# Fused GAT and GIN residual-norm kernel in raw Bass: gain computation and its ordering in the Vector stream between the first layer norm and the GIN stage

A Trainium2 kernel in raw Bass, reviewed for correctness before it was run.

## The reference

~~~python
import numpy as np
import jax
import jax.numpy as jnp
def _softmax(x, axis=-1):
    return jax.nn.softmax(x, axis=axis)
def _gelu(x):
    return jax.nn.gelu(x, approximate=True)
def _silu(x):
    return jax.nn.silu(x)
def _sigmoid(x):
    return jax.nn.sigmoid(x)
def _layernorm(x, axis=-1, eps=1e-05):
    m = jnp.mean(x, axis=axis, keepdims=True)
    v = jnp.var(x, axis=axis, keepdims=True)
    return (x - m) / jnp.sqrt(v + eps)
def _scatter_add(tgt, idx, src, axis=0):
    return tgt.at[idx].add(src)
def _segment_sum(src, seg, n):
    return jax.ops.segment_sum(src, seg, n)
kernel_name = 'mk_adj_resnorm_d2_adj_r2_29b0ca'
def setup_inputs(seed: int=0):
    np.random.seed(seed)
    _w = jnp.asarray
    def _rec_inputs():
        import jax
        import jax.numpy as jnp
        _gk = jax.random.key(seed)
        x = -0.000929 + 1 * jax.random.normal(jax.random.fold_in(_gk, 1), (4096, 128), jnp.float32)
        _a = jax.random.bernoulli(jax.random.fold_in(_gk, 2), 0.000488281, (4096, 4096))
        _a = jnp.logical_or(_a, jnp.swapaxes(_a, -1, -2))
        _a = jnp.logical_or(_a, jnp.eye(4096, dtype=bool))
        _af = _a.astype(jnp.float32)
        adj = _af
        return (x, adj)
    x, adj = _rec_inputs()
    def _L0_gnn_setup():
        import jax, jax.numpy as jnp
        import numpy as np
        N = 2048
        IN_F = 128
        OUT_F = 128
        H = 4
        FH = OUT_F // H
        ALPHA = 0.2
        DENSITY = 0.01
        key = jax.random.key(seed)
        k1, k2, k3, k4 = jax.random.split(key, 4)
        h = jax.random.normal(k1, (N, IN_F), dtype=jnp.float32)
        adj = (jax.random.uniform(k2, (N, N)) < DENSITY).astype(jnp.float32)
        adj = adj.at[jnp.arange(N), jnp.arange(N)].set(1.0)
        W = jax.random.normal(k3, (IN_F, H * FH), dtype=jnp.float32) / np.sqrt(IN_F)
        a = jax.random.normal(k4, (H, 2 * FH), dtype=jnp.float32) * 0.1
        return {'h': h, 'adj': adj, 'W': W, 'a': a}
    _L0_gnn_all = _L0_gnn_setup()
    _L0_gnn_in = {k: v for k, v in _L0_gnn_all.items() if k in ('W', 'a')}
    del _L0_gnn_all
    def _L1_gnn_setup():
        import jax, jax.numpy as jnp
        import numpy as np
        N = 4096
        D = 128
        L = 3
        def _cxin_conv(x, a, eps, W, b):
            ax = a @ x
            h = ax + (1.0 + eps[0]) * ax
            for i in range(L):
                h = jax.nn.relu(h @ W[i].T + b[i])
            return h
        key = jax.random.key(seed)
        ks = jax.random.split(key, 8)
        s = 1.0 / np.sqrt(D)
        return {'x1': jax.random.normal(ks[0], (N, D), jnp.float32), 'x2': jax.random.normal(ks[1], (N, D), jnp.float32), 'G1': jax.random.uniform(ks[2], (N, N), jnp.float32), 'G2': jax.random.uniform(ks[3], (N, N), jnp.float32), 'eps1': jnp.zeros((1,), jnp.float32), 'eps2': jnp.zeros((1,), jnp.float32), 'W1': jax.random.normal(ks[4], (L, D, D), jnp.float32) * s, 'b1': jnp.zeros((L, D), jnp.float32), 'W2': jax.random.normal(ks[5], (L, D, D), jnp.float32) * s, 'b2': jnp.zeros((L, D), jnp.float32), 'Wm': jax.random.normal(ks[6], (D, 2 * D), jnp.float32) * (1.0 / np.sqrt(2 * D)), 'bm': jnp.zeros((D,), jnp.float32)}
    _L1_gnn_all = _L1_gnn_setup()
    _L1_gnn_in = {k: v for k, v in _L1_gnn_all.items() if k in ('x2', 'eps1', 'eps2', 'W1', 'b1', 'W2', 'b2', 'Wm', 'bm')}
    del _L1_gnn_all
    return {'x': x, 'adj': adj, 'L0_gnn_W': _L0_gnn_in['W'], 'L0_gnn_a': _L0_gnn_in['a'], 'L1_gnn_x2': _L1_gnn_in['x2'], 'L1_gnn_eps1': _L1_gnn_in['eps1'], 'L1_gnn_eps2': _L1_gnn_in['eps2'], 'L1_gnn_W1': _L1_gnn_in['W1'], 'L1_gnn_b1': _L1_gnn_in['b1'], 'L1_gnn_W2': _L1_gnn_in['W2'], 'L1_gnn_b2': _L1_gnn_in['b2'], 'L1_gnn_Wm': _L1_gnn_in['Wm'], 'L1_gnn_bm': _L1_gnn_in['bm']}
def reference(x, adj, L0_gnn_W, L0_gnn_a, L1_gnn_x2, L1_gnn_eps1, L1_gnn_eps2, L1_gnn_W1, L1_gnn_b1, L1_gnn_W2, L1_gnn_b2, L1_gnn_Wm, L1_gnn_bm):
    import jax
    import jax.numpy as jnp
    def _L0_gnn_ref(h, adj, W, a):
        import jax, jax.numpy as jnp
        import numpy as np
        N = 2048
        IN_F = 128
        OUT_F = 128
        H = 4
        FH = OUT_F // H
        ALPHA = 0.2
        DENSITY = 0.01
        n = h.shape[0]
        hp = (h @ W).reshape(n, H, FH)
        a_src, a_dst = (a[:, :FH], a[:, FH:])
        s = jnp.einsum('nhf,hf->hn', hp, a_src)
        d = jnp.einsum('nhf,hf->hn', hp, a_dst)
        e = jax.nn.leaky_relu(s[:, :, None] + d[:, None, :], ALPHA)
        e = jnp.where(adj[None, :, :] > 0, e, -jnp.inf)
        attn = jax.nn.softmax(e, axis=2)
        out = jnp.einsum('hij,jhf->ihf', attn, hp).reshape(n, H * FH)
        return jax.nn.elu(out)
    def _L1_gnn_ref(x1, x2, G1, G2, eps1, eps2, W1, b1, W2, b2, Wm, bm):
        import jax, jax.numpy as jnp
        import numpy as np
        N = 4096
        D = 128
        L = 3
        def _cxin_conv(x, a, eps, W, b):
            ax = a @ x
            h = ax + (1.0 + eps[0]) * ax
            for i in range(L):
                h = jax.nn.relu(h @ W[i].T + b[i])
            return h
        out1 = _cxin_conv(x1, G1, eps1, W1, b1)
        out2 = _cxin_conv(x2, G2, eps2, W2, b2)
        merged = jnp.concatenate((out1, out2), axis=1)
        return merged @ Wm.T + bm
    x = _layernorm(x + _L0_gnn_ref(x, adj, L0_gnn_W, L0_gnn_a), axis=-1)
    x = _layernorm(x + _L1_gnn_ref(x, L1_gnn_x2, adj, adj, L1_gnn_eps1, L1_gnn_eps2, L1_gnn_W1, L1_gnn_b1, L1_gnn_W2, L1_gnn_b2, L1_gnn_Wm, L1_gnn_bm), axis=-1)
    return x
_drawn_inputs = setup_inputs
def setup_inputs(seed=0):
    import zlib
    import numpy as np
    out = dict(_drawn_inputs(seed))
    spreads = {'L1_gnn_b1': (0.0, 0.1), 'L1_gnn_b2': (0.0, 0.1), 'L1_gnn_bm': (0.0, 0.1)}
    factors = {}
    for name, (base, spread) in spreads.items():
        noise = np.random.default_rng([zlib.crc32(name.encode()), seed]).standard_normal(out[name].shape)
        drawn = base * np.exp(spread * noise) if base else spread * noise
        out[name] = jnp.asarray(drawn.astype(out[name].dtype))
    for name, factor in factors.items():
        out[name] = (out[name] * factor).astype(out[name].dtype)
    return out
~~~

## The kernel before

This version failed with a data race:

~~~text
RaceCondition: Single-core race (core 0)
READ(gain) without proper synchronization with prior op WRITE(gain) which is DVE instruction #642, but this READ is only synchronized with DVE instructions through #641.
Prior Instruction I-5477 : DVE TensorScalarPtr out=[dt.float32@gain_set:[[2, 128], [1, 1]]] in=[dt.float32@eps_all_set:[[2, 128], [1, 1]], 2, 0.0009765625] op0=AluOpType.add reverse0=False op1=AluOpType.mult reverse1=False apply_transpose=False is_tensor_scalar_addr=False is_scalar_tensor_tensor=False is_tensor_tensor_scan=False negate_second_output=False 
Current Instruction I-4642 : ACT Activation wait:S[merged]>=R[Activation_tmp_4636] out=[dt.float32@s_all_set:[[4096, 128], [1, 512]]] in=[dt.float32@ps_set:[[4096, 128], [1, 512]], 0, dt.float32@gain_set:[[2, 128], [1, 1]], 0] func=ActivationFunctionType.Copy  update:S[hid_ready]++1
~~~

~~~python
from contextlib import ExitStack
import concourse.bass as bass
from concourse import mybir
F32 = mybir.dt.float32
F16 = mybir.dt.float16
F8 = mybir.dt.float8e4
U8 = mybir.dt.uint8
I32 = mybir.dt.int32
ALU = mybir.AluOpType
ACT = mybir.ActivationFunctionType
X = mybir.AxisListType.X
RMAX = bass.bass_isa.ReduceOp.max
P = 128
Q = 32
NB = P // Q
K = 4
FP8_ONE = 56.0
STEP_GAIN = 2.0 ** 60
SPLIT = 2.0 ** 11
HP_TOP = 2.0 ** 13
Y_GAIN = 2.0 ** 10
RING = 4
ACT_STEPS = 10
SLOPE = 0.2
LN_EPS = 1e-5
def gat_gin_resnorm_kernel(nc, x, adj, w, a, x2, eps1, eps2, w1, b1, w2, b2, wm, bm, out):
    N, F = x.shape
    H, FH = a.shape[0], a.shape[1] // 2
    NT = N // P
    NC = NT // K
    CH = K * P
    JB = N // NB
    G = FH + 1
    HB = 4 * G
    ACC = H * HB + H * 2 * G
    BANK0 = 3 * HB
    L = w1.shape[0]
    with ExitStack() as ctx:
        def sb(name, shape, dt):
            return ctx.enter_context(nc.sbuf_tensor(name, shape, dt))
        def sem(name):
            return ctx.enter_context(nc.semaphore(name))
        s_dram = nc.dram_tensor("s_rows", [H, N], F32).ap()
        xs = sb("xs", [P, NT, F], F32)
        gat = sb("gat", [P, NT, F], F32)
        hv = sb("hv", [P, NT, H, HB], F16)
        rows = sb("rows", [P, 2, NB, JB], F32)
        mask = sb("mask", [P, 2, NB * JB], U8)
        maskT = sb("maskT", [P, 2, NC, CH], I32)
        ring = sb("ring", [P, RING, H, CH], I32)
        s_all = sb("s_all", [P, 2, H, CH], F32)
        sums = sb("sums", [P, K, ACC], F32)
        ident = sb("ident", [P, P], F32)
        wext = sb("wext", [P, F + 2 * H], F32)
        ds = sb("ds", [P, NT, 2 * H], F32)
        dneg = sb("dneg", [P, NT, H], F32)
        dbig = sb("dbig", [P, NT, H], F32)
        uw = sb("uw", [P, 2, NT, H], F32)
        top = sb("top", [P, H + 1], F32)
        topall = sb("topall", [P, H + 1], F32)
        hscale = sb("hscale", [P, 1], F32)
        rden = sb("rden", [P, K, H], F32)
        x2top = sb("x2top", [P, 4], F32)
        wt = sb("wt", [P, 2 * L + 2, P], F32)
        bias = sb("bias", [P, 2 * L], F32)
        bm_all = sb("bm_all", [P, F], F32)
        gain = sb("gain", [P, 2], F32)
        eps_all = sb("eps_all", [P, 2], F32)
        mean = sb("mean", [P, NT], F32)
        var = sb("var", [P, NT], F32)
        std = sb("std", [P, NT], F32)
        rstd = sb("rstd", [P, NT], F32)
        ps = ctx.enter_context(nc.psum_tensor("ps", [P, 8, 512], F32))
        flat_ring = ring[:].rearrange("p r h i -> p (r h i)").bitcast(F32)
        xT = flat_ring[:, 0:N]
        wraw = flat_ring[:, N:N + (2 * L + 2) * P].rearrange("p (l n) -> p l n", n=P)
        t_a = flat_ring[:, 0:NT * F].rearrange("p (t f) -> p t f", f=F)
        t_b = flat_ring[:, NT * F:2 * NT * F].rearrange("p (t f) -> p t f", f=F)
        s_rows = s_all[:].rearrange("p r h i -> p (r h i)")[0:H, :]
        flat_sums = sums[:].rearrange("p t n -> p (t n)")
        part = flat_sums[:, 0:2 * NT * G].rearrange("p (r t g) -> p r t g", r=2, g=G)
        a_all = flat_sums[:, 2 * NT * G:2 * NT * G + H * 2 * FH].rearrange("p (h f) -> p h f", h=H)
        vz = flat_sums[:, ACC * K - 2 * NT * H:ACC * K].rearrange("p (q t h) -> p q t h", q=2, h=H)
        yx = hv[:].rearrange("p t h n -> p (t h n)")[:, 0:4 * NT * F].rearrange(
            "p (q t f) -> p q t f", q=4, f=F)
        hid = s_all[:].rearrange("p r h i -> p (r h) i")
        res = flat_sums[:, 0:3 * K * F].rearrange("p (r k f) -> p r k f", r=3, f=F)
        ring8 = ring[:].rearrange("p r h i -> p (r h i)").bitcast(U8).rearrange(
            "p (r h i k) -> p r h i k", r=RING, h=H, k=K)
        ringf8 = ring[:].rearrange("p r h i -> p (r h i)").bitcast(F8).rearrange(
            "p (r h i k) -> p r h i k", r=RING, h=H, k=K)
        maskTf8 = maskT[:].rearrange("p r c i -> p (r c i)").bitcast(F8).rearrange(
            "p (r c i k) -> p r c i k", r=2, c=NC, k=K)
        x_v = x.rearrange("(b c w k) f -> b w c (k f)", b=NB, c=NC, w=Q)
        x2_v = x2.rearrange("(b c w k) f -> b w c (k f)", b=NB, c=NC, w=Q)
        out_v = out.rearrange("(b c w k) f -> c b w (k f)", b=NB, c=NC, w=Q)
        adj_v = adj.rearrange("(B c w k) (b j) -> c k b w B j", B=NB, c=NC, w=Q, b=NB)
        s_v = s_dram.rearrange("h (c i) -> c h i", i=CH)
        x_landed = sem("x_landed")
        w_landed = sem("w_landed")
        gin_w_landed = sem("gin_w_landed")
        x2_landed = sem("x2_landed")
        adj_landed = [sem(f"adj_landed{r}") for r in range(2)]
        s_stored = sem("s_stored")
        s_landed = [sem(f"s_landed{r}") for r in range(2)]
        out_stored = sem("out_stored")
        ident_zero = sem("ident_zero")
        ident_ready = sem("ident_ready")
        topall_ready = sem("topall_ready")
        wext_ready = sem("wext_ready")
        pe_pro = sem("pe_pro")
        act_pro = sem("act_pro")
        dve_pro = sem("dve_pro")
        chain = sem("chain")
        vz_ready = sem("vz_ready")
        uw_ready = sem("uw_ready")
        exp_ready = sem("exp_ready")
        part_ready = sem("part_ready")
        first_ready = sem("first_ready")
        rest_ready = sem("rest_ready")
        second_ready = sem("second_ready")
        masked = sem("masked")
        turned = sem("turned")
        act_steps = sem("act_steps")
        dve_steps = sem("dve_steps")
        b_ready = sem("b_ready")
        b_used = sem("b_used")
        acc_done = sem("acc_done")
        act_evac = sem("act_evac")
        dve_evac = sem("dve_evac")
        g_chain = sem("g_chain")
        den_ready = sem("den_ready")
        rden_ready = sem("rden_ready")
        combined = sem("combined")
        neg_ready = sem("neg_ready")
        elu_exp = sem("elu_exp")
        cent_ready = sem("cent_ready")
        sq_ready = sem("sq_ready")
        var_ready = sem("var_ready")
        std_ready = sem("std_ready")
        y_ready = sem("y_ready")
        y_first = sem("y_first")
        y_second = sem("y_second")
        x2_top = sem("x2_top")
        x2_topall = sem("x2_topall")
        x2_scale = sem("x2_scale")
        x2_first = sem("x2_first")
        x2_second = sem("x2_second")
        gin_done = sem("gin_done")
        hid_ready = sem("hid_ready")
        mlp_done = sem("mlp_done")
        merged = sem("merged")
        sum_ready = sem("sum_ready")
        o_sq = sem("o_sq")
        o_var = sem("o_var")
        o_std = sem("o_std")
        o_ready = sem("o_ready")
        passed = sem("passed")
        def wait(eng, s, value):
            if not isinstance(value, int) or value > 0:
                eng.wait_ge(s, value)
        def wait_apart(eng, counts):
            for q, v in counts:
                wait(eng, q, v)
            eng.sem_inc(passed, 1)
        def attention_chunks(eng, chunk):
            chunk(0, 0)
            with eng.Fori(0, (NC - 2) // 2) as i:
                chunk(i * 2 + 1, 1)
                chunk(i * 2 + 2, 0)
            chunk(NC - 1, 1)
        steps = [(k, h) for k in range(K) for h in range(H)]
        act_share, dve_share = steps[:ACT_STEPS], steps[ACT_STEPS:]
        block = ctx.enter_context(nc.Block())
        @block.sync
        def _(sp):
            sp.dma_start(wext[:, 0:F], w).then_inc(w_landed, 16)
            sp.dma_start(a_all, a.partition_broadcast(P)).then_inc(w_landed, 16)
            for b in range(NB):
                sp.dma_start(xs[b * Q:(b + 1) * Q, :, :].rearrange("p (c k) f -> p c (k f)", k=K),
                             x_v[b]).then_inc(x_landed, 16)
            def load_chunk(n, c):
                for t in range(K):
                    wait(sp, masked, n * K + t - 1)
                    for b in range(NB):
                        sp.dma_start(rows[b * Q:(b + 1) * Q, t % 2, :, :],
                                     adj_v[c, t, b]).then_inc(adj_landed[t % 2], 16)
            for l in range(L):
                sp.dma_start(wraw[:, l, :], w1[l]).then_inc(gin_w_landed, 16)
                sp.dma_start(wraw[:, L + l, :], w2[l]).then_inc(gin_w_landed, 16)
            sp.dma_start(wraw[:, 2 * L:2 * L + 2, :],
                         wm.rearrange("o (q i) -> o q i", q=2)).then_inc(gin_w_landed, 16)
            with nc.allow_non_contiguous_dma("a bias per partition"):
                sp.dma_start(bias[:, 0:L], b1.rearrange("l f -> f l")).then_inc(gin_w_landed, 16)
                sp.dma_start(bias[:, L:2 * L], b2.rearrange("l f -> f l")).then_inc(gin_w_landed, 16)
            sp.dma_start(bm_all[:], bm.partition_broadcast(P)).then_inc(gin_w_landed, 16)
            sp.dma_start(eps_all[:, 0:1], eps1.partition_broadcast(P)).then_inc(gin_w_landed, 16)
            sp.dma_start(eps_all[:, 1:2], eps2.partition_broadcast(P)).then_inc(gin_w_landed, 16)
            load_chunk(0, 0)
            with sp.Fori(1, NC) as n:
                load_chunk(n, n)
            with sp.Fori(0, NC) as n:
                load_chunk(n + NC, n)
        @block.gpsimd
        def _(pool):
            pool.memset(ident[:], 0.0).then_inc(ident_zero, 1)
            pool.wait_ge(ident_zero, 1)
            pool.affine_select(out=ident[:], in_=ident[:], compare_op=ALU.not_equal, fill=1.0, base=0,
                               pattern=[[-1, P]], channel_multiplier=1).then_inc(ident_ready, 1)
            pool.wait_ge(dve_pro, NC + NC)
            pool.dma_start(s_dram, s_rows).then_inc(s_stored, 16)
            pool.wait_ge(dve_pro, NC + NC + 1)
            pool.partition_all_reduce(topall[:], top[:], P, RMAX).then_inc(topall_ready, 1)
            pool.wait_ge(s_stored, 16)
            for n in range(2):
                pool.dma_start(s_all[:, n, :, :], s_v[n].partition_broadcast(P)).then_inc(s_landed[n], 16)
            def load_s(n, par):
                pool.wait_ge(act_steps, (n - 1) * NC)
                pool.wait_ge(dve_steps, (n - 1) * NC)
                pool.dma_start(s_all[:, par, :, :],
                               s_v[n].partition_broadcast(P)).then_inc(s_landed[par], 16)
            def combine(n, last=False):
                o = sums[:].rearrange("p t n -> p t n")
                full = o[:, :, 0:H * HB].rearrange("p t (h q g) -> p t h q g", h=H, q=4)
                az = o[:, :, H * HB:ACC].rearrange("p t (h q g) -> p t h q g", h=H, q=2)
                base = n * 4
                pool.wait_ge(act_evac, n * K + K)
                pool.wait_ge(dve_evac, n * K + K)
                for t in range(K):
                    last = pool.tensor_tensor(full[:, t, :, 2:4, :], az[:, t, :, :, :],
                                              full[:, t, :, 2:4, :], ALU.subtract)
                last.then_inc(g_chain, 1)
                wait_apart(pool, [(g_chain, base + 1)])
                for t in range(K):
                    last = pool.tensor_scalar(full[:, t, :, 1:4:2, :], full[:, t, :, 1:4:2, :],
                                              1.0 / SPLIT, None, ALU.mult)
                last.then_inc(g_chain, 1)
                pool.wait_ge(g_chain, base + 2)
                for t in range(K):
                    last = pool.tensor_tensor(full[:, t, :, 0:4:2, :], full[:, t, :, 0:4:2, :],
                                              full[:, t, :, 1:4:2, :], ALU.add)
                last.then_inc(g_chain, 1)
                pool.wait_ge(g_chain, base + 3)
                for q in range(2):
                    last = pool.tensor_tensor(
                        full[:, :, :, 2 * q, :], full[:, :, :, 2 * q, :],
                        uw[:, q, bass.ds(n * K, K), :].unsqueeze(3).to_broadcast([P, K, H, G]), ALU.mult)
                last.then_inc(g_chain, 1)
                pool.wait_ge(g_chain, base + 4)
                pool.tensor_tensor(full[:, :, :, 0, :], full[:, :, :, 0, :], full[:, :, :, 2, :],
                                   ALU.add).then_inc(den_ready, 1)
                pool.wait_ge(den_ready, n + 1)
                pool.wait_ge(rden_ready, n + 1)
                pool.tensor_tensor(
                    gat[:, bass.ds(n * K, K), :].rearrange("p t (h g) -> p t h g", h=H),
                    full[:, :, :, 0, 0:FH],
                    rden[:].unsqueeze(3).to_broadcast([P, K, H, FH]), ALU.mult).then_inc(combined, 1)
            pool.wait_ge(uw_ready, 2)
            with pool.Fori(0, (NC - 2) // 2) as i:
                combine(i * 2)
                load_s(i * 2 + 2, 0)
                combine(i * 2 + 1)
                load_s(i * 2 + 3, 1)
            combine(NC - 2)
            combine(NC - 1)
            pool.wait_ge(b_used, NC * NC)
            for b in range(NB):
                pool.dma_start(t_b[b * Q:(b + 1) * Q, :, :].rearrange("p (c k) f -> p c (k f)", k=K),
                               x2_v[b]).then_inc(x2_landed, 16)
            pool.wait_ge(x2_top, 1)
            pool.partition_all_reduce(x2top[:, 1:2], x2top[:, 0:1], P, RMAX).then_inc(x2_topall, 1)
            with pool.Fori(0, NC) as n:
                pool.wait_ge(o_ready, n + 1)
                for b in range(NB):
                    pool.dma_start(out_v[n, b],
                                   res[b * Q:(b + 1) * Q, 2, :, :].rearrange("p k f -> p (k f)")
                                   ).then_inc(out_stored, 16)
                pool.wait_ge(out_stored, (n + 1) * 16 * NB)
        @block.tensor
        def _(pe):
            pe.wait_ge(ident_ready, 1)
            pe.wait_ge(x_landed, 16 * NB)
            for g in range(NC):
                for k in range(K):
                    last = pe.transpose(ps[:, g, k * P:(k + 1) * P], xs[:, g * K + k, :], ident[:])
                last.then_inc(pe_pro, 1)
            pe.wait_ge(wext_ready, 1)
            for g in range(NC):
                pe.wait_ge(act_pro, g + 1)
                if g >= 4:
                    pe.wait_ge(act_pro, NC + g - 4 + 1)
                    pe.wait_ge(dve_pro, g - 4 + 1)
                if g == 0:
                    pe.wait_ge(act_pro, NC)
                for half in range(2):
                    bank = 2 * (g % 4) + half
                    for k in range(2):
                        t = g * K + 2 * half + k
                        last = pe.matmul(ps[:, bank, k * 256:k * 256 + F + 2 * H], xT[:, t * P:(t + 1) * P],
                                         wext[:], start=(k == 0), stop=(k == 1), skip_group_check=True)
                last.then_inc(pe_pro, 1)
            pe.wait_ge(act_pro, 2 * NC)
            pe.wait_ge(dve_pro, NC)
            for g in range(NC):
                pe.matmul(ps[0:H, g, :], wext[:, F + H:F + 2 * H], xT[:, g * CH:(g + 1) * CH],
                          start=True, stop=True).then_inc(pe_pro, 1)
            pe.wait_ge(gin_w_landed, 16 * (2 * L + 6))
            pe.wait_ge(dve_pro, 2 * NC)
            for j in range(2 * L + 2):
                last = pe.transpose(ps[:, j // 4, (j % 4) * P:(j % 4 + 1) * P], wraw[:, j, :], ident[:])
            last.then_inc(pe_pro, 1)
            pe.wait_ge(second_ready, 2 * H)
            pe.wait_ge(act_pro, 2 * NC + 1)
            def attend(n, par):
                for c in range(NC):
                    m = n * NC + c
                    wait_apart(pe, [(b_ready, m + 1)])
                    for t in range(K):
                        if c == 0:
                            wait_apart(pe, [(act_evac, n * K + (t + 1 - K)),
                                            (dve_evac, n * K + (t + 1 - K))])
                        for k in range(K):
                            cols = slice(t * P, (t + 1) * P)
                            for h in range(H):
                                bank, at = (2 * t, h * HB) if h < 3 else (2 * t + 1, 0)
                                mm = pe.matmul(ps[:, bank, at:at + HB], ringf8[:, c % RING, h, cols, k],
                                               hv[:, c * K + k, h, :],
                                               start=(c == 0 and k == 0 and h in (0, 3)),
                                               stop=(c == NC - 1 and k == K - 1), skip_group_check=True)
                            if t == K - 1 and k == K - 1:
                                mm.then_inc(b_used, 1)
                            mm = pe.matmul(ps[:, 2 * t + 1, HB:HB + H * 2 * G], maskTf8[:, par, c, cols, k],
                                           hv[:, c * K + k, :, 2 * G:4 * G],
                                           start=False, stop=(c == NC - 1 and k == K - 1),
                                           skip_group_check=True)
                        if c == NC - 1:
                            mm.then_inc(acc_done, 1)
            attention_chunks(pe, attend)
            def layers(n):
                def layer(l):
                    for q in range(2):
                        pe.wait_ge(hid_ready, n * (2 * L + 2) + 2 * l + q + 1)
                        pe.matmul(ps[:, 4 + q, :], wt[:, q * L + l, :], hid[:, 2 * q + l % 2, :],
                                  start=True, stop=True).then_inc(mlp_done, 1)
                def merge():
                    pe.wait_ge(hid_ready, n * (2 * L + 2) + 2 * L + 2)
                    wait(pe, sum_ready, n)
                    for k in range(K):
                        for q in range(2):
                            mm = pe.matmul(ps[:, 6, k * F:(k + 1) * F],
                                           hid[:, 2 * q + L % 2, k * P:(k + 1) * P], wt[:, 2 * L + q, :],
                                           start=(k == 0 and q == 0), stop=(q == 1), skip_group_check=True)
                    mm.then_inc(merged, 1)
                return [lambda l=l: layer(l) for l in range(L)] + [merge]
            def gather(n, par, before):
                work = layers(before) if before is not None else []
                wait_apart(pe, [(turned, n * K + (NC * K + K))])
                for c in range(NC):
                    if c == 0:
                        wait_apart(pe, [(hid_ready, n * (2 * L + 2) + (2 - 2 * (2 * L + 2)))])
                    for k in range(K):
                        for q in range(4):
                            mm = pe.matmul(ps[:, 2 * par + q // 2, :], yx[:, q, c * K + k, :],
                                           maskTf8[:, par, c, :, k],
                                           start=(c == 0 and k == 0 and q % 2 == 0),
                                           stop=(c == NC - 1 and k == K - 1 and q % 2 == 1))
                    if c == NC - 1:
                        mm.then_inc(gin_done, 1)
                    if work and c % 2 == 1:
                        work.pop(0)()
            pe.wait_ge(y_second, 1)
            pe.wait_ge(x2_second, 1)
            pe.wait_ge(act_evac, NC * K)
            pe.wait_ge(dve_evac, NC * K)
            gather(0, 0, None)
            gather(1, 1, 0)
            with pe.Fori(0, (NC - 2) // 2) as i:
                gather(i * 2 + 2, 0, i * 2 + 1)
                gather(i * 2 + 3, 1, i * 2 + 2)
            for step in layers(NC - 1):
                step()
        @block.scalar
        def _(act):
            for g in range(NC):
                act.wait_ge(pe_pro, g + 1)
                act.activation(xT[:, g * CH:(g + 1) * CH], ps[:, g, :], ACT.Copy).then_inc(act_pro, 1)
            for g in range(NC):
                act.wait_ge(pe_pro, NC + g + 1)
                for half in range(2):
                    t = g * K + 2 * half
                    last = act.activation(
                        gat[:, t:t + 2, :],
                        ps[:, 2 * (g % 4) + half, :].rearrange("p (k n) -> p k n", k=2)[:, :, 0:F], ACT.Copy)
                last.then_inc(act_pro, 1)
            act.wait_ge(exp_ready, 1)
            act.activation(vz[:, 0], ds[:, :, 0:H], ACT.Exp).then_inc(vz_ready, 1)
            act.activation(vz[:, 1], ds[:, :, 0:H], ACT.Exp, scale=SLOPE).then_inc(vz_ready, 1)
            act.wait_ge(exp_ready, 3)
            act.activation(uw[:, 0], uw[:, 0], ACT.Exp).then_inc(uw_ready, 1)
            act.activation(uw[:, 1], uw[:, 1], ACT.Exp, scale=-1.0).then_inc(uw_ready, 1)
            for j in range(2 * H):
                h, q = j // 2, j % 2
                act.wait_ge(part_ready, j + 1)
                act.activation(hv[:, :, h, 2 * q * G:(2 * q + 1) * G], part[:, j % 2],
                               ACT.Copy).then_inc(first_ready, 1)
                act.wait_ge(rest_ready, j + 1)
                act.activation(hv[:, :, h, (2 * q + 1) * G:(2 * q + 2) * G], part[:, j % 2],
                               ACT.Copy, scale=SPLIT).then_inc(second_ready, 1)
            act.wait_ge(pe_pro, 3 * NC + 1)
            act.activation(wt[:].rearrange("p l n -> p (l n)"),
                           ps[:, 0:2, :].rearrange("p b n -> p (b n)"), ACT.Copy).then_inc(act_pro, 1)
            act.wait_ge(act_pro, 2 * NC + 1)
            def evacuate(n):
                wait(act, combined, n)
                for t in range(K):
                    act.wait_ge(acc_done, n * K + (t + 1))
                    act.activation(sums[:, t, 0:BANK0], ps[:, 2 * t, 0:BANK0],
                                   ACT.Copy).then_inc(act_evac, 1)
            def compare(n, par):
                for c in range(NC):
                    m = n * NC + c
                    counts = [(b_used, m + (1 - RING))]
                    if c == 0:
                        counts.append((s_landed[par], (n + (2 - par)) * 8))
                    wait_apart(act, counts)
                    for k, h in act_share:
                        last = act.activation(ringf8[:, c % RING, h, :, k], s_all[:, par, h, :],
                                              ACT.Sigmoid, bias=dbig[:, c * K + k, h:h + 1],
                                              scale=STEP_GAIN, saturate=False)
                    last.then_inc(act_steps, 1)
                    if c == 1 and not (isinstance(n, int) and n == 0):
                        evacuate(n - 1)
            attention_chunks(act, compare)
            evacuate(NC - 1)
            act.wait_ge(neg_ready, 1)
            act.activation(t_a, t_a, ACT.Exp).then_inc(elu_exp, 1)
            act.wait_ge(x2_scale, 1)
            act.activation(yx[:, 2], t_b, ACT.Copy, scale=x2top[:, 2:3]).then_inc(x2_first, 1)
            act.wait_ge(cent_ready, 1)
            act.activation(t_a, xs[:], ACT.Square).then_inc(sq_ready, 1)
            act.wait_ge(var_ready, 1)
            act.activation(std[:], var[:], ACT.Sqrt).then_inc(std_ready, 1)
            act.wait_ge(y_ready, 1)
            act.activation(yx[:, 0], xs[:], ACT.Copy, scale=Y_GAIN).then_inc(y_first, 1)
            def gin_layers(n, par):
                base = n * (2 * L + 2)
                act.wait_ge(gin_done, n + 1)
                for q in range(2):
                    wait(act, merged, n)
                    act.activation(hid[:, 2 * q, :], ps[:, 2 * par + q, :], ACT.Copy,
                                   scale=gain[:, q:q + 1]).then_inc(hid_ready, 1)
                for l in range(L):
                    for q in range(2):
                        act.wait_ge(mlp_done, n * 2 * L + 2 * l + q + 1)
                        act.activation(hid[:, 2 * q + (l + 1) % 2, :], ps[:, 4 + q, :], ACT.Relu,
                                       bias=bias[:, q * L + l:q * L + l + 1]).then_inc(hid_ready, 1)
                act.wait_ge(o_var, n + 1)
                act.activation(std[:, 0:K], var[:, 0:K], ACT.Sqrt).then_inc(o_std, 1)
            with act.Fori(0, NC // 2) as i:
                gin_layers(i * 2, 0)
                gin_layers(i * 2 + 1, 1)
        @block.vector
        def _(dve):
            links = [0]
            def link(ins):
                links[0] += 1
                ins.then_inc(chain, 1)
                dve.wait_ge(chain, links[0])
            dve.wait_ge(w_landed, 32)
            wv = wext[:, 0:F].rearrange("p (h f) -> p h f", h=H)
            for q, at in ((1, F), (0, F + H)):
                link(dve.tensor_tensor(part[:, 0, 0:H, 0:FH], wv, a_all[:, :, q * FH:(q + 1) * FH], ALU.mult))
                last = dve.tensor_reduce(wext[:, at:at + H], part[:, 0, 0:H, 0:FH], X, ALU.add)
                if q == 1:
                    link(last)
            last.then_inc(wext_ready, 1)
            for g in range(NC):
                dve.wait_ge(act_pro, NC + g + 1)
                for half in range(2):
                    t = g * K + 2 * half
                    last = dve.tensor_copy(
                        ds[:, t:t + 2, :],
                        ps[:, 2 * (g % 4) + half, :].rearrange("p (k n) -> p k n", k=2)[:, :, F:F + 2 * H])
                last.then_inc(dve_pro, 1)
            for g in range(NC):
                dve.wait_ge(pe_pro, 2 * NC + g + 1)
                dve.tensor_copy(s_rows[:, g * CH:(g + 1) * CH], ps[0:H, g, :]).then_inc(dve_pro, 1)
            dve.wait_ge(dve_pro, NC)
            dve.wait_ge(act_pro, 2 * NC)
            dve.tensor_reduce(top[:, 0:H], ds[:, :, 0:H].rearrange("p t h -> p h t"), X, ALU.max)
            dve.tensor_scalar(dneg[:], ds[:, :, 0:H], -1.0, None, ALU.mult)
            link(dve.tensor_scalar(dbig[:], ds[:, :, 0:H], STEP_GAIN, None, ALU.mult))
            dve.tensor_reduce(top[:, H:H + 1], gat[:].rearrange("p t f -> p (t f)"), X, ALU.max,
                              apply_absolute_value=True).then_inc(dve_pro, 1)
            dve.wait_ge(topall_ready, 1)
            dall = topall[:, 0:H].unsqueeze(1).to_broadcast([P, NT, H])
            link(dve.tensor_tensor(ds[:, :, H:2 * H], ds[:, :, H:2 * H], dall, ALU.add))
            dve.tensor_tensor(ds[:, :, 0:H], ds[:, :, 0:H], dall, ALU.subtract).then_inc(exp_ready, 1)
            dve.tensor_scalar(uw[:, 0], ds[:, :, H:2 * H], 1.0 - SLOPE, 0.0, ALU.mult,
                              ALU.min).then_inc(exp_ready, 1)
            dve.tensor_scalar(uw[:, 1], ds[:, :, H:2 * H], 1.0 - SLOPE, 0.0, ALU.mult,
                              ALU.max).then_inc(exp_ready, 1)
            link(dve.tensor_scalar(topall[:, H:H + 1], topall[:, H:H + 1], 1e-30, None, ALU.max))
            link(dve.reciprocal(hscale[:], topall[:, H:H + 1]))
            link(dve.tensor_scalar(gat[:], gat[:], hscale[:, 0:1], None, ALU.mult))
            dve.wait_ge(vz_ready, 2)
            link(dve.tensor_scalar(vz.rearrange("p q t h -> p (q t h)"),
                                   vz.rearrange("p q t h -> p (q t h)"), HP_TOP, None, ALU.mult))
            for j in range(2 * H):
                h, q = j // 2, j % 2
                wait(dve, second_ready, j - 1)
                dve.tensor_copy(part[:, j % 2, :, FH], vz[:, q, :, h])
                dve.tensor_tensor(part[:, j % 2, :, 0:FH], gat[:, :, h * FH:(h + 1) * FH],
                                  vz[:, q, :, h:h + 1].to_broadcast([P, NT, FH]),
                                  ALU.mult).then_inc(part_ready, 1)
                dve.wait_ge(part_ready, j + 1)
                dve.wait_ge(first_ready, j + 1)
                dve.tensor_tensor(part[:, j % 2], part[:, j % 2], hv[:, :, h, 2 * q * G:(2 * q + 1) * G],
                                  ALU.subtract).then_inc(rest_ready, 1)
            def turn(n, par, t):
                s = n * K + t
                dve.wait_ge(adj_landed[t % 2], (n * 2 + (t // 2 + 1)) * 16 * NB)
                wait(dve, turned, s - 1)
                dve.tensor_scalar(mask[:, t % 2, :], rows[:, t % 2, :, :].rearrange("p b j -> p (b j)"),
                                  0.0, FP8_ONE, ALU.is_gt, ALU.mult).then_inc(masked, 1)
                dve.wait_ge(masked, s + 1)
                dve.transpose(
                    maskT[:, par, :, t * P:(t + 1) * P].rearrange("p c (b i) -> p b c i", b=NB),
                    mask[:, t % 2, :].bitcast(I32).rearrange("p (b c w) -> p b c w", b=NB, w=Q)
                ).then_inc(turned, 1)
            for t in range(K):
                turn(0, 0, t)
            def evacuate(n):
                wait(dve, combined, n)
                for t in range(K):
                    dve.wait_ge(acc_done, n * K + (t + 1))
                    dve.tensor_copy(sums[:, t, BANK0:ACC], ps[:, 2 * t + 1, 0:ACC - BANK0]).then_inc(dve_evac, 1)
            def reciprocals(n):
                dve.wait_ge(den_ready, n + 1)
                dve.reciprocal(rden[:], sums[:, :, 0:H * HB].rearrange("p t (h n) -> p t h n", h=H)[:, :, :, FH]
                               ).then_inc(rden_ready, 1)
            def mask_group(n, par, c):
                m = n * NC + c
                dve.wait_ge(act_steps, m + 1)
                dve.wait_ge(dve_steps, m + 1)
                dve.tensor_tensor(ring[:, c % RING], ring[:, c % RING],
                                  maskT[:, par, c:c + 1, :].to_broadcast([P, H, CH]),
                                  ALU.bitwise_and).then_inc(b_ready, 1)
            def compare(n, par):
                first = isinstance(n, int) and n == 0
                for c in range(NC):
                    m = n * NC + c
                    wait(dve, b_used, m + (1 - RING))
                    if c == 0:
                        dve.wait_ge(s_landed[par], (n + (2 - par)) * 8)
                        dve.wait_ge(turned, n * K + K)
                    for k, h in dve_share:
                        last = dve.tensor_scalar(ring8[:, c % RING, h, :, k], s_all[:, par, h, :],
                                                 dneg[:, c * K + k, h:h + 1], FP8_ONE, ALU.is_gt, ALU.mult)
                    last.then_inc(dve_steps, 1)
                    if c > 0:
                        mask_group(n, par, c - 1)
                    if c == 1 and not first:
                        evacuate(n - 1)
                    if c == 4 and not first:
                        reciprocals(n - 1)
                    if c % 2 == 1:
                        if c == 1:
                            wait(dve, acc_done, n * K)
                        turn(n + 1, 1 - par, c // 2)
                mask_group(n, par, NC - 1)
            dve.wait_ge(act_pro, 2 * NC + 1)
            attention_chunks(dve, compare)
            evacuate(NC - 1)
            reciprocals(NC - 1)
            am = topall[:, H:H + 1]
            dve.wait_ge(combined, NC)
            dve.wait_ge(b_used, NC * NC)
            dve.tensor_scalar(t_a, gat[:], am, 0.0, ALU.mult, ALU.min).then_inc(neg_ready, 1)
            link(dve.tensor_scalar(gat[:], gat[:], am, 0.0, ALU.mult, ALU.max))
            link(dve.tensor_tensor(xs[:], xs[:], gat[:], ALU.add))
            dve.wait_ge(x2_landed, 16 * NB)
            dve.tensor_reduce(x2top[:, 0:1], t_b.rearrange("p t f -> p (t f)"), X, ALU.max,
                              apply_absolute_value=True).then_inc(x2_top, 1)
            dve.wait_ge(elu_exp, 1)
            link(dve.scalar_tensor_tensor(out=xs[:], in0=t_a, scalar=-1.0, in1=xs[:],
                                          op0=ALU.add, op1=ALU.add))
            dve.wait_ge(x2_topall, 1)
            link(dve.tensor_scalar(x2top[:, 1:2], x2top[:, 1:2], 1e-30, None, ALU.max))
            link(dve.tensor_scalar(x2top[:, 3:4], x2top[:, 1:2], 1.0 / HP_TOP, None, ALU.mult))
            dve.reciprocal(x2top[:, 2:3], x2top[:, 3:4]).then_inc(x2_scale, 1)
            link(dve.tensor_reduce(mean[:], xs[:], X, ALU.add))
            link(dve.tensor_scalar(mean[:], mean[:], 1.0 / F, None, ALU.mult))
            dve.tensor_tensor(xs[:], xs[:], mean[:].unsqueeze(2).to_broadcast([P, NT, F]),
                              ALU.subtract).then_inc(cent_ready, 1)
            dve.wait_ge(x2_first, 1)
            dve.scalar_tensor_tensor(out=yx[:, 3], in0=t_b, scalar=x2top[:, 2:3], in1=yx[:, 2],
                                     op0=ALU.mult, op1=ALU.subtract).then_inc(x2_second, 1)
            dve.wait_ge(sq_ready, 1)
            link(dve.tensor_reduce(var[:], t_a, X, ALU.add))
            dve.tensor_scalar(var[:], var[:], 1.0 / F, LN_EPS, ALU.mult, ALU.add).then_inc(var_ready, 1)
            dve.wait_ge(std_ready, 1)
            link(dve.reciprocal(rstd[:], std[:]))
            dve.tensor_tensor(xs[:], xs[:], rstd[:].unsqueeze(2).to_broadcast([P, NT, F]),
                              ALU.mult).then_inc(y_ready, 1)
            dve.wait_ge(y_ready, 1)
            dve.wait_ge(y_first, 1)
            dve.scalar_tensor_tensor(out=yx[:, 1], in0=xs[:], scalar=Y_GAIN, in1=yx[:, 0],
                                     op0=ALU.mult, op1=ALU.subtract).then_inc(y_second, 1)
            dve.tensor_scalar(gain[:, 0:1], eps_all[:, 0:1], 2.0, 1.0 / Y_GAIN, ALU.add, ALU.mult)
            dve.tensor_scalar(gain[:, 1:2], eps_all[:, 1:2], 2.0, x2top[:, 3:4], ALU.add, ALU.mult)
            link(dve.tensor_tensor(xs[:], xs[:], bm_all[:].unsqueeze(1).to_broadcast([P, NT, F]), ALU.add))
            def finish(n):
                cen, sq, o = res[:, 0], res[:, 1], res[:, 2]
                at = n * 5
                base = links[0]
                dve.wait_ge(merged, n + 1)
                dve.tensor_tensor(cen, ps[:, 6, :].rearrange("p (k f) -> p k f", k=K),
                                  xs[:, bass.ds(n * K, K), :], ALU.add).then_inc(sum_ready, 1)
                dve.wait_ge(sum_ready, n + 1)
                dve.tensor_reduce(mean[:, 0:K], cen, X, ALU.add).then_inc(chain, 1)
                dve.wait_ge(chain, at + (base + 1))
                dve.tensor_scalar(mean[:, 0:K], mean[:, 0:K], 1.0 / F, None, ALU.mult).then_inc(chain, 1)
                dve.wait_ge(chain, at + (base + 2))
                dve.tensor_tensor(cen, cen, mean[:, 0:K].unsqueeze(2).to_broadcast([P, K, F]),
                                  ALU.subtract).then_inc(chain, 1)
                dve.wait_ge(chain, at + (base + 3))
                dve.tensor_tensor(sq, cen, cen, ALU.mult).then_inc(chain, 1)
                dve.wait_ge(chain, at + (base + 4))
                dve.tensor_reduce(var[:, 0:K], sq, X, ALU.add).then_inc(o_sq, 1)
                dve.wait_ge(o_sq, n + 1)
                dve.tensor_scalar(var[:, 0:K], var[:, 0:K], 1.0 / F, LN_EPS, ALU.mult,
                                  ALU.add).then_inc(o_var, 1)
                dve.wait_ge(o_std, n + 1)
                dve.reciprocal(rstd[:, 0:K], std[:, 0:K]).then_inc(chain, 1)
                dve.wait_ge(chain, at + (base + 5))
                wait(dve, out_stored, n * (16 * NB))
                dve.tensor_tensor(o, cen, rstd[:, 0:K].unsqueeze(2).to_broadcast([P, K, F]),
                                  ALU.mult).then_inc(o_ready, 1)
            def gin_chunk(n, par):
                wait(dve, gin_done, n)
                for t in range(K):
                    turn(n + (NC + 1), 1 - par, t)
                if not (isinstance(n, int) and n == 0):
                    finish(n - 1)
            gin_chunk(0, 0)
            with dve.Fori(0, (NC - 2) // 2) as i:
                gin_chunk(i * 2 + 1, 1)
                gin_chunk(i * 2 + 2, 0)
            finish(NC - 2)
            finish(NC - 1)
_INS = ['x', 'adj', 'L0_gnn_W', 'L0_gnn_a', 'L1_gnn_x2', 'L1_gnn_eps1', 'L1_gnn_eps2', 'L1_gnn_W1',
        'L1_gnn_b1', 'L1_gnn_W2', 'L1_gnn_b2', 'L1_gnn_Wm', 'L1_gnn_bm']
_OUTS = [((4096, 128), 'float32')]
def kernel(**inputs):
    import numpy as _np
    import concourse.bacc as _bacc
    from concourse import mybir as _mybir
    from concourse.bass_utils import run_bass_kernel_spmd as _run
    nc = _bacc.Bacc("TRN2", target_bir_lowering=False, num_devices=1)
    arrays, args = {}, []
    for name in _INS:
        a = _np.ascontiguousarray(inputs[name])
        arrays[f"in_{name}_dram"] = a
        args.append(nc.dram_tensor(f"in_{name}_dram", a.shape, _mybir.dt.from_np(a.dtype), kind="ExternalInput").ap())
    for i, (shape, dtype) in enumerate(_OUTS):
        dt = _mybir.dt.from_np(_np.dtype(dtype))
        args.append(nc.dram_tensor(f"out_{i}_dram", shape, dt, kind="ExternalOutput").ap())
    gat_gin_resnorm_kernel(nc, *args)
    r = _run(nc, [arrays], core_ids=[0])
    got = tuple(r.results[0][f"out_{i}_dram"] for i in range(len(_OUTS)))
    return got[0]
~~~

## The change

The kernel runs a graph-attention layer, a residual layer norm, a two-branch GIN layer with a merge, and a second residual layer norm, with hand-placed semaphores on five engines. In the GIN stage ScalarE rescales the aggregated features by `gain`, which undoes the fp16 scaling of `y` and `x2` and applies the factor `2 + eps`. This version computes both columns of `gain` on VectorE before the instruction that increments `y_second`. TensorE's wait on that semaphore then carries them to ScalarE through `gin_done`. An explicit wait on `gin_w_landed` precedes the reads of `eps_all`.

~~~diff
--- before.py
+++ after.py
@@ -602,14 +602,15 @@
             dve.wait_ge(std_ready, 1)
             link(dve.reciprocal(rstd[:], std[:]))
             dve.tensor_tensor(xs[:], xs[:], rstd[:].unsqueeze(2).to_broadcast([P, NT, F]),
                               ALU.mult).then_inc(y_ready, 1)
+            dve.wait_ge(gin_w_landed, 16 * (2 * L + 6))
+            dve.tensor_scalar(gain[:, 0:1], eps_all[:, 0:1], 2.0, 1.0 / Y_GAIN, ALU.add, ALU.mult)
+            dve.tensor_scalar(gain[:, 1:2], eps_all[:, 1:2], 2.0, x2top[:, 3:4], ALU.add, ALU.mult)
             dve.wait_ge(y_ready, 1)
             dve.wait_ge(y_first, 1)
             dve.scalar_tensor_tensor(out=yx[:, 1], in0=xs[:], scalar=Y_GAIN, in1=yx[:, 0],
                                      op0=ALU.mult, op1=ALU.subtract).then_inc(y_second, 1)
-            dve.tensor_scalar(gain[:, 0:1], eps_all[:, 0:1], 2.0, 1.0 / Y_GAIN, ALU.add, ALU.mult)
-            dve.tensor_scalar(gain[:, 1:2], eps_all[:, 1:2], 2.0, x2top[:, 3:4], ALU.add, ALU.mult)
             link(dve.tensor_tensor(xs[:], xs[:], bm_all[:].unsqueeze(1).to_broadcast([P, NT, F]), ALU.add))
             def finish(n):
                 cen, sq, o = res[:, 0], res[:, 1], res[:, 2]
                 at = n * 5
~~~

## The check

The check is the build for the chip, then a run in the instruction-level simulator with its race detector on. The run must end, and the outputs must be finite and agree with the reference within bounds. The ways it can end:

A. it passes
B. a data race: two accesses to the same memory (SBUF, PSUM or DRAM) that nothing orders, a PSUM bank conflict among them
C. a semaphore race: a wait that different increments can meet, or an increment or clear that is not ordered with a wait and can change what the wait sees
D. deadlock or hang: instructions wait on each other for ever, whether the build finds the cycle, the simulator stops, or the run times out
E. NaN or inf turns up in an output or on the way
F. wrong values: finite, but they differ from the reference by more than the check allows
G. a read of memory that was never written or still holds another tile's data, or an access out of bounds
H. the build refuses the kernel: no space, an operand or instruction that the hardware rules do not allow, or a check of the builder such as low-precision accumulation
I. the chip stops the program with an error

## The review, before the run

**The reported race.** VectorE writes `gain`, and ScalarE reads it in `gin_layers` with `scale=gain[:, q:q + 1]`. The old report says that read was synchronised through DVE #641 while the write was #642. Here #641 is the `y_second` instruction, and both `gain` writes followed it.

The writes now precede it. The chain is gain, gain, `y_second`, PE `pe.wait_ge(y_second, 1)`, gather, `gin_done`, ACT `act.wait_ge(gin_done, n + 1)`. The report counts one position for VectorE's instructions, so the increment of a later compute instruction covers the earlier compute instructions of the same engine. `last.then_inc(act_steps, 1)` already relies on this for ten activations.

**The new wait.** The increments on `gin_w_landed` are six weight loads, `wm`, `b1`, `b2`, `bm`, `eps1` and `eps2`, twelve DMAs in all. That gives 192, which equals `16 * (2 * L + 6)`. SP issues them unconditionally near its start, so the wait cannot hang or pass early. `x2top[:, 3:4]` was linked earlier.

**xs reuse.** `yx[:, 1]` reads `xs`, then the `bm_all` addition overwrites it on the same engine with no wait between. The earlier run already executed this order, and also the `t_a`/`gat` pair (read `gat`, then overwrite it), without a report. ScalarE's read of `xs` is closed by `dve.wait_ge(y_first, 1)`.

The earlier run stopped at ScalarE's gain read, so everything after it needs its own proof.

**hid_ready and mlp_done.**
- ScalarE makes 2 + 6 = 8 `hid_ready` increments per chunk, matching `2 * L + 2`. Layer l, branch q waits for 8n+2l+q+1, exactly its producer.
- `mlp_done` rises 6 per chunk, and ScalarE waits for 6n+2l+q+1.
- A Relu overwrites a hid slot only after a later layer's matmul is done. The slot the merge reads is protected by `wait(act, merged, n)`.

**PSUM.**
- Gathers alternate banks 0–1 and 2–3. Reuse waits for 8n−14, which is both copies of chunk n−2.
- Layers use banks 4 and 5. The next matmul waits for the Relu that drained the bank.
- The merge uses bank 6 behind `wait(pe, sum_ready, n)`. It starts once, then overwrites cleared columns and accumulates, which agrees with the Trainium skill's page "PSUM — Partial Sum Buffer".
- Attention's banks are drained before gather by the `act_evac` and `dve_evac` waits at 32.

**Masks.** Gather n needs 4n+36 turns, meaning turn chunk n+8, made in `gin_chunk(n-1)`. `gin_chunk(n)` overwrites the other slot after `gin_done >= n`. Turns 9–15 plus the earlier 0–8 make 16 chunks, and SP loads 16.

**Cycles.** `gin_chunk(n)` issues its turns before `finish(n-1)`. `merge(n-1)` comes at c = 7 of gather n, after `gin_done`. ScalarE waits on `o_var` only after its Relus. The last merge runs in `layers(NC - 1)`, and `finish(6)` and `finish(7)` follow the loop. No cycle appears.

**finish.** There are five `chain` increments per call, matching `at = n * 5`. `std`, `var` and `rstd` are ordered by `o_var`, `o_std` and chain. The output slot waits for 64n on `out_stored`, and GpSimd waits for 64(n+1). Between `finish(6)` and `finish(7)`, `cen` is only a same-engine write after read, the kind already accepted.

**Aliases.** `res` lies over `sums` after `combined >= 8`. `hid` lies over `s_all` after all comparisons. `yx` needs 16384 of `hv`'s 16896 elements.

**Layout and numerics.**
- The 32×32 transposes put column t·128+p on node (p, tile 4n+t), matching `xs` and `out_v`.
- Normalised y is at most about 11.3, so the fp16 value stays near 11,600; x2 is capped at 8192. Both keep a residual term.
- The gains are (2+eps1)/1024 and (2+eps2)·max/8192, the exact inverses of the scales times 2+eps.
- Adding `bm` to the residual is equivalent to the reference.

**Least trusted place.** The back-to-back `finish` calls at the tail, with the loop-register waits of the MLP, deserve the least trust because the earlier run never reached them.

Chances: A 87%, B 5%, C 1%, D 2%, E 1%, F 3%, G 0.5%, H 0.3%, I 0.2%.

Forecast: A.

## The result

The version failed with a data race.

~~~text
RaceCondition: Single-core race (core 0)
WRITE(sums) without proper synchronization with prior op READ(sums) which is DVE instruction #754, but this WRITE is only synchronized with DVE instructions through #753.
Prior Instruction I-5692 : DVE TensorTensor wait:S[out_stored]>=R[DVE_tmp_5689] out=[dt.float32@sums_set+1024:[[3168, 128], [1, 512]]] in=[dt.float32@sums_set:[[3168, 128], [1, 512]], dt.float32@rstd_set:[[32, 128], [1, 4], [0, 128]]] op=AluOpType.mult  update:S[o_ready]++1
Current Instruction I-5696 : DVE TensorTensor wait:S[merged]>=7 out=[dt.float32@sums_set:[[3168, 128], [1, 512]]] in=[dt.float32@ps_set+3072:[[4096, 128], [1, 512]], dt.float32@xs_set+3072:[[4096, 128], [1, 512]]] op=AluOpType.add  update:S[sum_ready]++1
~~~

## The repair

A later version passed the same check. Against the failing version:

~~~diff
--- before.py
+++ after.py
@@ -615,6 +615,7 @@
                 cen, sq, o = res[:, 0], res[:, 1], res[:, 2]
                 at = n * 5
                 base = links[0]
+                wait(dve, o_ready, n)
                 dve.wait_ge(merged, n + 1)
                 dve.tensor_tensor(cen, ps[:, 6, :].rearrange("p (k f) -> p k f", k=K),
                                   xs[:, bass.ds(n * K, K), :], ALU.add).then_inc(sum_ready, 1)
~~~

## Why

**What collided.** `res` is a view of `flat_sums`, so the message's `sums` is the output stage's scratch. `cen` is `res[:, 0]`, elements 0 to 511. `o` is `res[:, 2]`, which starts at 1024 and matches `sums_set+1024`. The tensor is 4 × 792 = 3168 wide, as printed.

The prior instruction is the last one of `finish`: it reads `cen` and `rstd`, writes `o` and increments `o_ready`. The current one is the first of the next `finish`, which overwrites `cen` with `ps` bank 6 plus `xs`.

**Which trips.** NC is 8. The current wait is the constant `merged>=7` and the `xs` offset is 3072 = 24 × 128. With `n * K` = 24, this is `finish(NC - 2)`, that is `finish(6)`, after the loop.

The prior wait holds a register, so that instruction lies in the loop. The loop runs three trips. At i = 2, `gin_chunk(i * 2 + 2, 0)` is `gin_chunk(6, 0)`, which ends in `finish(5)`. Nothing stands between that call and `finish(6)`.

**Why nothing orders them.**
- The last wait of VectorE on itself in `finish(5)` is `dve.wait_ge(chain, at + (base + 5))`. It covers the reciprocal, and the `o` multiply follows it. This agrees with "through #753" against #754.
- `merged` at 7 does not help. The seventh merge waits for `sum_ready` 6, from the first instruction of `finish(5)`, and for `hid_ready`. ScalarE produced that after `o_var` 6, which still precedes the `o` multiply.
- `o_ready` is waited on only by GpSimd. `finish(6)` waits on `out_stored` only before its own `o` write, long after overwriting `cen`.

**Why earlier trips passed.** Inside the loop each `finish` but the last is followed by the four `turn` calls of the next `gin_chunk`. Each has `dve.wait_ge(masked, s + 1)` on a VectorE instruction later than the `o` multiply, which orders everything before it. The tail calls have no turns between them. `finish(6)` to `finish(7)` has the same gap, but the run stopped before it.

**Relation to the change.** The `gain` edit did not create this fault. `finish` and the tail calls are the same in the version before, whose run stopped earlier at ScalarE's read of `gain`. That report did not return, so the moved `gain` lines cleared it. Neither they nor the `gin_w_landed` wait has any bearing on `sums`.

**The repair.** The single line `wait(dve, o_ready, n)` is the cure. Each `finish` increments `o_ready` once, so a value of n means the last instruction of `finish(n-1)` has completed. `finish(6)` waits for 6 and `finish(7)` for 7. At n = 0 in the loop the wait is for zero. Only earlier VectorE instructions raise the count, so it cannot hang. It adds real order and does not merely hide the accesses. In the loop it repeats what the turns already gave. The later version passed.

**Not settled.** Two other VectorE pairs read a buffer and then overwrite it with no wait, and the run went past both: `xs` at `y_second` and the `bm_all` addition, and `gat` after `t_a`. In both, the overwriting instruction also reads the buffer in place, while the flagged one does not read `sums`. That difference fits the result, but nothing shown states the checker's rule.

## On a chip

Nothing shown proves harm. The Trainium skill's page "VectorE: DVE Perf Modes" describes a flush of the pipe after every operation, but it also says that a next operation that is not held starts earlier. By that page's model the flagged write is not held, because the operands around it all start in the first quadrant, so the flush cannot be counted on here. The same-engine stale data that the page measured are reads after writes, not this write after a read, so the harm on a chip is open.

## The review in hindsight

The review named the right place, the back-to-back `finish` calls, but had dismissed it: "Between `finish(6)` and `finish(7)`, `cen` is only a same-engine write after read, the kind already accepted."

That step assumed that the `xs` and `gat` pairs stood for every write after read on one engine. Both of those overwrite in place, reading the buffer they write. The `cen` write takes its inputs from `ps` and `xs` only.

The kernel itself shows the other kind being ordered by hand. `wait(dve, turned, s - 1)` stands before `mask` is rewritten, and `if q == 1: link(last)` stands before `part` is rewritten after the reduction that read it.

The review also looked only at 6 to 7. The same gap opens one call earlier, where the loop exits from `finish(5)` straight into `finish(6)`. Listing the VectorE waits between the `o` multiply and the next `cen` write would have shown `masked` waits in the loop and only the wait on `merged` at the tail.

The reading of the `gain` chain was right, and so were the counts on `gin_w_landed`, `hid_ready` and `chain`.

## What to carry to other kernels

When a loop body is also called after the loop, list the waits between two consecutive calls at the loop's exit: order supplied by other work inside the loop can be missing there. Check the first write of a call against the last read of the call before it, even on one engine, because this check can report a write after a read there too. A pair that passed settles nothing about pairs of another form: here the unreported pairs were in-place updates. When a run stopped at its first race, all later code is still unproven.
